# A change to a kernel

A Trainium2 kernel in raw Bass. Each change is traced through the code before it is run; then its result is given, and at the end why.

## The inputs

The reference program's inputs, by name, type and shape:

~~~text
L0_attn_x: float32 [4, 512, 128]
L0_attn_W_dq: float32 [64, 128]
L0_attn_W_uq: float32 [128, 64]
L0_attn_W_dkv: float32 [64, 128]
L0_attn_W_uk: float32 [128, 64]
L0_attn_W_uv: float32 [128, 64]
L0_attn_W_o: float32 [128, 128]
L0_ffn_router_w: float32 [128, 8]
L0_ffn_w0_kernel: float32 [8, 128, 688]
L0_ffn_w1_kernel: float32 [8, 128, 688]
L0_ffn_wo_kernel: float32 [8, 688, 128]
L1_attn_Wq: float32 [128, 128]
L1_attn_Wk: float32 [128, 128]
L1_attn_Wv: float32 [128, 128]
L1_attn_Wo: float32 [128, 128]
L1_attn_bo: float32 [128]
L1_ffn_Wr1: float32 [128, 32]
L1_ffn_br1: float32 [32]
L1_ffn_Wr2: float32 [32, 8]
L1_ffn_br2: float32 [8]
L1_ffn_Ws1: float32 [128, 512]
L1_ffn_bs1: float32 [512]
L1_ffn_Ws2: float32 [512, 128]
L1_ffn_bs2: float32 [128]
L1_ffn_We1: float32 [8, 128, 512]
L1_ffn_be1: float32 [8, 512]
L1_ffn_We2: float32 [8, 512, 128]
L1_ffn_be2: float32 [8, 128]
~~~

## The kernel

This version passes the check below. Parts that the changes do not touch are left out, as marked.

~~~python
from contextlib import ExitStack
import concourse.bass as bass
from concourse import mybir
F32 = mybir.dt.float32
F32R = mybir.dt.float32r
F16 = mybir.dt.float16
U32 = mybir.dt.uint32
I32 = mybir.dt.int32
BF16 = mybir.dt.bfloat16
ALU = mybir.AluOpType
ACT = mybir.ActivationFunctionType
AX = mybir.AxisListType.X
P = 128
BATCH, SEQ, C = 4, 512, 128
TOK = BATCH * SEQ
TILES = TOK // P
QT = SEQ // P
BLOCKS = TOK // 512
EPS = 1e-5
G, E = 8, 8
GTOK = TOK // G
CAP = (int(2.0 * GTOK / E) + 3) // 4 * 4
HID0 = 688
HCH = -(-HID0 // P)
# ... lines 25 to 29 left out
SLOTS = E * CAP
# ... lines 31 to 34 left out
SPLIT_AT = {c: [(slice(0, 2), slice(2 * HP * k, min(2 * HP * (k + 1), HAT[-1])))] for k, c in enumerate(SPLIT_STEPS)}
# ... lines 36 to 44 left out
TURN = [2, 4]
# ... lines 46 to 54 left out
STATIC = E
SLOTS1 = 256
SPARE = TOP * TOK // SLOTS1 - 1
# ... lines 58 to 62 left out
TILE_ORDER = [0, 1] + [v for n in range(6) for v in (STATIC + 2 * n, STATIC + 2 * n + 1, 2 + n)] + list(range(STATIC + 12, STATIC + SPARE))
# ... lines 64 to 72 left out
GROUPS1 = 8
# ... lines 74 to 77 left out
QUADS = NH // 4
UNITS = BATCH * QUADS
POWER_NORMS = tuple(range(2, 2 + BLOCKS)) + tuple(range(2 + BLOCKS, 2 + 2 * BLOCKS)) + (4 * BLOCKS + 2, 4 * BLOCKS + 3)
# ... lines 81 to 136 left out
    def step(self, ins):
        self.need(self.mark(ins))
# ... lines 139 to 150 left out
def program(nc, a, const, out):
    ctx = ExitStack()
    with ctx:
# ... lines 154 to 157 left out
        def over(name, under, skip, shape, dt):
            return nc.alloc_sbuf_tensor_at(name, shape, dt, offset=where[under] + skip)
# ... lines 160 to 175 left out
        X = sb("X", [P, TILES, C])
# ... lines 177 to 179 left out
        XTH = over("xt_high", "normed", 4 * TOK, [P, TOK], F32R)
# ... lines 181 to 199 left out
        at = [(2 * HW0 + HCH * C) * n for n in range(2)]
        w_f = [warena[:, o:o + 2 * HW0].rearrange("p (k h) -> p k h", k=2) for o in at]
        wo_s = [warena[:, o + 2 * HW0:o + 2 * HW0 + HCH * C].rearrange("p (c m) -> p c m", c=HCH) for o in at]
        wide = sb("wide", [P, TILES, SLOTS])
        wide_r = over("wide_r", "wide", 0, [P, TILES, SLOTS], F32R)
        cmb = sb("cmb", [P, 4, SLOTS])
        XNH = over("xn_high", "cmb", 0, [P, TILES, C], F32R)
        XNL = over("xn_low", "normed", 0, [P, TILES, C], F32R)
        XTL = over("xt_low", "cmb", 0, [P, TOK], F32R)
        wo_h = over("wo_high", "aarena", 4 * EARLY * HID1, [P, 2, HCH, C], F32R)
        w_h = over("w_high", "aarena", 4 * (EARLY * HID1 + 2 * HCH * C), [P, 2, HW0], F32R)
        ei = sb("ei", [P, E, G, CAP])
        eo = sb("eo", [P, G, E, CAP])
        ei_h = over("ei_high", "ei", 0, [P, E, G, CAP], F32R)
        w_l = [over(f"w_low{n}", "warena", 4 * o, [P, 2, HW0], F32R) for n, o in enumerate(at)]
        wo_l = [over(f"wo_low{n}", "warena", 4 * (o + 2 * HW0), [P, HCH, C], F32R) for n, o in enumerate(at)]
        hid0_f = normed[:, 0:RING0 * 512].rearrange("p (c s) -> p c s", c=RING0)
        hid0_l = over("hid0_low", "normed", 0, [P, RING0, 512], F32R)
        hid0_h = over("hid0_high", "normed", 4 * RING0 * 512, [P, RING0, 512], F32R)
# ... lines 219 to 227 left out
        u1l = over("u1_low", "u1", 0, [P, E1, HID1], F32R)
        d1l = over("d1_low", "d1", 0, [P, E1, ICH, C], F32R)
        ei_l = over("ei_low", "d1", 0, [P, E, G, CAP], F32R)
        u1h = over("u1_high", "aarena", 0, [P, E1, HID1], F32R)
        d1h = over("d1_high", "warena", 0, [P, E1, ICH, C], F32R)
        eo_f = eo[:, :, :, :].rearrange("p g e c -> p (g e c)")
        h1 = eo_f[0:RH + 1, 0:TOK]
        wide_f = wide[:, :, :].rearrange("p t s -> p (t s)")
        def wide_part(k, n):
            return wide_f[:, 1024 * k:1024 * k + n]
        hid_h = over("hid_high", "wide", 0, [P, RING, SLOTS1], F32R)
# ... lines 239 to 245 stand in the diff
        token16 = sb("token16", [P, TILES], F16)
        a16, b16 = [sb(n, [P, PAIRS1], F16) for n in ("a16", "b16")]
        y_t = over("y_turned", "ei", 0, [P, 2, ROWS1, C], F32)
        x_t = over("x_rows", "ei", 12288, [P, X_RING, ROWS1, C], F32)
        xh = over("x_high", "ei", 6144, [P, 3, SLOTS1], F32R)
        xl = over("x_low", "ei", 9216, [P, 3, SLOTS1], F32R)
        y_s = over("y_cols", "ei", 4096, [P, 2, SLOTS1], F32)
        spare_at = [("normed", 0), ("eo", 0), ("wide", 8 * RING * SLOTS1), ("eo", 8192)]
        spare_uh = [over(f"spare_uh{n}", u, o, [P, HID1], F32R) for n, (u, o) in enumerate(spare_at)]
        spare_ul = [over(f"spare_ul{n}", u, o + 2048, [P, HID1], F32R) for n, (u, o) in enumerate(spare_at)]
        spare_dh = [over(f"spare_dh{n}", u, o + 4096, [P, ICH, C], F32R) for n, (u, o) in enumerate(spare_at)]
        spare_dl = [over(f"spare_dl{n}", u, o + 6144, [P, ICH, C], F32R) for n, (u, o) in enumerate(spare_at)]
# ... lines 258 to 270 left out
        y_d = nc.dram_tensor("y_d", ((STATIC + SPARE) * SLOTS1, C), F32).ap()
        awk, at = {}, 0
        for n, rows, cols in (("dq", KVL, C), ("uq", C, KVL), ("dkv", KVL, C), ("uk", C, KVL), ("uv", C, KVL),
# ... lines 274 to 276 left out
            awk[n] = eo_f[0:rows, at:at + cols]
            at += cols
# ... lines 279 to 292 left out
        va = [eo_f[:, 512 * n:512 * n + 512].rearrange("p (t r v) -> p t r v", t=QT, r=4) for n in range(4)]
# ... lines 294 to 298 left out
        o_T = over("o_T", "nm", 0, [P, 4 * P], F32)
# ... lines 300 to 317 left out
        def experts_of(bank, at, n):
            return bank[:, at:at + n * E].rearrange("p (t e) -> p t e", e=E)
# ... lines 320 to 323 left out
        gates_p, key_p = [experts_of(B[5], n * TILES * E, TILES) for n in range(2)]
        m12_p = experts_of(B[5], 2 * TILES * E, PAIRS1)
        m1_p, m2_p = [experts_of(B[5], n * TILES * E, TILES) for n in (2, 3)]
        rest_p = experts_of(B[5], 3 * TILES * E, TILES)
        x_in, ident_in, const_in, aw_in, f0_in, f1_in, consts_up, zeros_up, x_out = [
            sem(n) for n in "x_in ident_in const_in aw_in f0_in f1_in consts_up zeros_up x_out".split()]
        vec_self, pool_self = sem("vec_self"), sem("pool_self")
        prep_ps, prep_sb = sem("prep_ps"), sem("prep_sb")
        ln = sems("ln", "var std xn xt_ps xt xl")
        split_h, split_l, d1_in = sem("split_h"), sem("split_l"), sem("d1_in")
# ... lines 334 to 340 stand in the diff
              sems("f1", F1), sems("at1", MX)]
        PH.append(dict(PH[3]))
        for half, s in enumerate(PH):
            s["half"] = half
            s["split"] = {3: 0, 5: 1}.get(half)
            s["pass"] = {0: 0, 2: 1}.get(half)
            s["pass1"] = {3: 0, 5: 1}.get(half)
        PER1 = dict(xn_out=64, ones_row=1, h1_ps=4, h1=4, logits=1, shifted=1, ex=1, m=1, ranked=1, oh=PAIRS1 // OH_CHUNK, table=1, idx=1,
                    spare=1, dlt=1, tanh=1, up=ICH * UNITS1, silu=ICH * UNITS1, hi=TILES1,
# ... lines 350 to 356 stand in the diff
            PER1[f"sw{r}"] = 64 * len(range(r, SPARE, SPARE_RING))
        def n1(s, name, n):
            return n + s["pass1"] * PER1[name]
        def projected(n):
            return EARLY_QK[n % 2] if isinstance(n, int) and n < 6 else 6
        def maxima_bank(u, g):
            return B[EARLY_ROWS[g % 2]] if isinstance(u, int) and u == 0 else B[g % 2]
        block = ctx.enter_context(nc.Block())
        x_turned = B[4][:, 0:SLOTS1]
        def head_products(queries, slot, q0, q1):
# ... lines 367 to 384 left out
        def _(sp):
            sp.dma_start(IDENT, const[:, 0:P]).then_inc(ident_in, 16)
            xv = a["L0_attn_x"].rearrange("b (t p) c -> p (b t) c", p=P)
            for q in range(4):
                sp.dma_start(X[:, 4 * q:4 * q + 4, :], xv[:, 4 * q:4 * q + 4, :]).then_inc(x_in, 16)
# ... lines 390 to 430 left out
            def mixing(s):
                with sp.Fori(0, BATCH) as i:
                    for n in range(4):
                        sp.wait_ge(s["o"], 4 * i + n + 1)
                        sp.dma_start(heads_d[bass.ds(i, 1), :, P * n:P * n + P, :].rearrange("b h p d -> p (b h) d"),
                                     o_all[:, bass.ds(4 * i + n, 1), :].rearrange("p t (h d) -> p (t h) d", h=NH))\
                          .then_inc(s["o_out"], 16)
                    sp.wait_ge(s["o_out"], 64 * i + 64)
                    rows = heads_d[bass.ds(i, 1), :, :, :].rearrange("b h s d -> (b h s d)")
                    sp.dma_start(o_rows[:, bass.ds(4 * i, 4), :], rows.rearrange("(t p c) -> p t c", p=P, c=C))\
                      .then_inc(s["rows"], 16)
            def mixture1(s):
# ... lines 443 to 456 left out
                def y_rows(v):
                    sp.wait_ge(s["taken"], n1(s, "taken", v + 1))
                    rows = slice(SLOTS1 * TILE_ORDER[v], SLOTS1 * (TILE_ORDER[v] + 1))
                    sp.dma_start(y_d[rows, :].rearrange("(s p) c -> p s c", p=P), y_t[:, v % 2, :, :])\
# ... lines 461 to 468 left out
                for v in range(TILES1):
# ... lines 470 to 473 left out
                    y_rows(v)
# ... lines 475 to 485 left out
            mixing(PH[4])
            mixture1(PH[5])
            for q in range(4):
                sp.wait_ge(PH[5]["x"], n1(PH[5], "x", q + 1))
                sp.dma_start(out.rearrange("b (t p) c -> p (b t) c", p=P)[:, 4 * q:4 * q + 4, :],
                             X[:, 4 * q:4 * q + 4, :]).then_inc(x_out, 16)
            sp.wait_ge(x_out, 64)
        @block.gpsimd
        def _(pool):
# ... lines 495 to 501 left out
            def token_low(s):
                for q in range(BLOCKS):
                    pool.wait_ge(mx0["xh"], BLOCKS * s["pass"] + q + 1)
# ... lines 505 to 514 left out
            def low_parts(s):
                def pair(i, last=False):
                    for n in range(2):
                        e = E * s["pass"] + 2 * i + n
                        for k, (rows, c) in enumerate(((HP, slice(0, HCH - 1)), (HSZ[-1], slice(HCH - 1, HCH)))):
# ... lines 520 to 525 left out
                        if not (last and n == 1):
                            gate(4 * i + 2 * n + 2, 1 - n)
                            for piece, cols in enumerate(SPLIT_AT.values()):
# ... lines 529 to 546 left out
            def inverse_root(t0, t1, part):
                pool.wait_ge(ln["var"], part)
                pool.tensor_tensor(rstd[:, t0:t1], std[:, t0:t1], neg_half[:, t0:t1], ALU.pow).then_inc(ln["std"], 1)
            def early_roots():
                for q in range(BLOCKS):
                    inverse_root(4 * q, 4 * q + 4, POWER_NORMS[q])
            def values(s):
                def fill(b, j):
                    pool.tensor_copy(va[j][:, :, :, 0:HD],
                                     vtok[:, bass.ds(4 * b, 4), 4 * HD * j:4 * HD * (j + 1)]
                                     .rearrange("p t (r d) -> p t r d", r=4)).then_inc(s["va"], 1)
                pool.wait_ge(s["v"], 4)
                for j in range(4):
                    ins = pool.memset(va[j][:, :, :, :], 0.0)
                ch.step(ins)
                for j in range(4):
                    pool.memset(va[j][:, :, :, HD:HD + 1], 1.0)
                for j in range(4):
                    fill(0, j)
                zero = pool.to_reg(0.0)
                def mask(u, x0, x1):
                    for x in range(x0, x1):
                        kt, rp = x // 2, x % 2
                        block = pt[:, kt, 2 * rp:2 * rp + 2, P * kt:P * kt + P]
                        pool.wait_ge(s["exp"], 8 * u + x + 1)
                        pool.affine_select(block, block, [[0, 2], [1, P]], ALU.is_ge, zero, base=0, channel_multiplier=-1)\
                            .then_inc(s["masked"], 1)
                mask(0, 0, 8)
                for u in range(1, UNITS - 3):
                    mask(u, 0, 3)
# ... lines 577 to 590 stand in the diff
                    pool.tensor_tensor(*head_products(q_t[:, j, :], j, NH - POOL_HEADS, NH), ALU.mult).then_inc(s["prod"], 1)
                def weigh(u, j):
                    pool.wait_ge(s["ex"], u + 1)
                    if not (isinstance(u, int) and u < 2):
                        pool.wait_ge(s["pv_free"], u - 1)
                    p4 = pr_t[:, j, :, :].unsqueeze(2).to_broadcast([P, NH, HD, NH])
                    v4 = kvT_t[:, j, 1, :, :].unsqueeze(1).to_broadcast([P, NH, HD, NH])
                    pool.tensor_tensor(pvp[:, j % 2, :].rearrange("p (q d k) -> p q d k", q=NH, d=HD), p4, v4, ALU.mult)\
                        .then_inc(s["pv"], 1)
                def step(u, j, last=False):
                    if not last:
# ... lines 602 to 607 stand in the diff
                        step(4 * i + n, n)
                for n in range(4):
                    step(12 + n, n, last=(n == 3))
                weigh(15, 3)
                inverse_root(0, TILES - QT, POWER_NORMS[-2])
                inverse_root(TILES - QT, TILES, POWER_NORMS[-1])
            def bias_row(s):
                pool.memset(h1[RH:RH + 1, :], 1.0).then_inc(s["ones_row"], 1)
            def split_weights():
                for n in range(EARLY, SPLITS):
# ... lines 618 to 629 left out
            def mixture1(s):
                if s["pass1"] == 1:
                    pool.wait_ge(ln["std"], POWER_NORMS[-1])
                    pool.wait_ge(ln["xt"], BLOCKS * s["half"] + 1)
                    bias_row(s)
                pool.wait_ge(s["idx"], n1(s, "idx", 1))
                pool.wait_ge(s["xn_out"], n1(s, "xn_out", 16 * BLOCKS))
                for v in range(STATIC + SPARE):
                    if v >= X_RING:
                        pool.wait_ge(s["xt"], n1(s, "xt", v - X_RING + 1))
                    for k in range(ROWS1):
                        at = ROWS1 * TILE_ORDER[v] + k
                        pool.indirect_dma_start(x_t[:, v % X_RING, k, :], None, xn_d[:, :],
                                                bass.IndirectOffsetOnAxis(ap=idx_u[:, at:at + 1], axis=0))\
                            .then_inc(s[f"xg{v % X_RING}"], 16)
# ... lines 645 to 657 stand in the diff
            early_roots()
            values(PH[1])
            token_low(PH[2])
            first_low(PH[2])
# ... lines 662 to 668 stand in the diff
            roots = 0
            def norm_std(t0, t1):
                nonlocal roots
                roots += 1
                while roots in POWER_NORMS:
                    roots += 1
                act.wait_ge(ln["var"], roots)
                act.activation(std[:, t0:t1], std[:, t0:t1], ACT.Sqrt).then_inc(ln["std"], 1)
            def plain_rows(s, q, bank):
                act.wait_ge(ln["xt_ps"], BLOCKS * s["half"] + q + 1)
                act.activation(XT[:, 512 * q:512 * q + 512], bank, ACT.Copy).then_inc(ln["xt"], 1)
# ... lines 680 to 695 left out
            def mixture0(s, first):
# ... lines 697 to 700 left out
                for q in range(BLOCKS):
                    act.wait_ge(ln["xn"], TILES * s["half"] + 4 * q + 4)
                    act.activation(XNH[:, 4 * q:4 * q + 4, :], XN[:, 4 * q:4 * q + 4, :], ACT.Copy).then_inc(mx0["xh"], 1)
# ... lines 704 to 762 left out
            def slots_turned(s, g):
                act.wait_ge(s["eot_ps"], g + 1)
                act.activation(ei[:, g, :, :].rearrange("p a b -> p (a b)"), B[g % 2], ACT.Copy)\
                   .then_inc(s["eot"], 1)
            def mixture1(s, f):
                def high_rows(q):
                    act.wait_ge(ln["xt_ps"], BLOCKS * s["half"] + q + 1)
                    act.activation(XTH[:, 512 * q:512 * q + 512], B[TURNED1[s["pass1"]][q]], ACT.Copy).then_inc(ln["xt"], 1)
# ... lines 771 to 824 left out
                def shared(w):
                    act.wait_ge(s["down"], n1(s, "down", w + 1))
                    act.wait_ge(s["turned"], n1(s, "turned", w - 1))
                    act.activation(y_s[:, w % 2, :], B[6 + w % 2][:, 0:SLOTS1], ACT.Identity, bias=be2c[:, E:E1])\
                       .then_inc(s["sh"], 1)
                def inputs(w):
                    act.wait_ge(s["xt"], n1(s, "xt", w + 1))
                    if w >= 3:
                        act.wait_ge(s["up"], n1(s, "up", ICH * (w - 2)))
                    act.activation(xh[:, w % 3, :], x_turned, ACT.Copy).then_inc(s["xh"], 1)
# ... lines 835 to 848 left out
            def attention(s, f, after):
# ... lines 850 to 865 left out
                def step(u, j, base, do, turned={}):
                    n = base
                    for x in range(8):
                        kt, rp = x // 2, x % 2
                        q0 = P * kt
                        act.wait_ge(s["st"], 8 * u + x + 1)
                        act.activation(pt[:, kt, 2 * rp:2 * rp + 2, q0:SEQ], pairs[1 + rp][:, :, q0:SEQ],
                                       ACT.Exp, scale=SCALE).then_inc(s["exp"], 1)
                        if x in turned:
                            plain_rows(after, turned[x], B[TURNED0[1][turned[x]]])
                        if x in (0, 4) and "a" in do:
                            hi(n, x // 4)
                            n += 1
                        if x == 1 and "o" in do:
                            act.wait_ge(s["pv"], u)
                            act.activation(osb, B[7], ACT.Copy).then_inc(s["os"], 1)
                        if x == 2 and "m" in do:
                            max_hi(n, u + 1, (j + 1) % 4)
                            n += 1
# ... lines 885 to 910 left out
                step(13, 1, 58, "mo")
                step(14, 2, 60, "mo", {4: 0, 6: 1})
                step(15, 3, 62, "o", {0: 2})
                act.wait_ge(s["pv"], UNITS)
                act.activation(osb, B[7], ACT.Copy).then_inc(s["os"], 1)
            def mixing(s):
# ... lines 917 to 928 left out
                def turned(b):
# ... lines 930 to 951 left out
                with act.Fori(0, BATCH - 2) as i:
                    for n in range(4):
                        evacuate(4 * i + n + 7, (n + 3) % 4)
                        if n == 2:
                            turned(i)
# ... lines 957 to 961 left out
                turned(BATCH - 2)
                turned(BATCH - 1)
# ... lines 964 to 968 left out
            mixing(PH[4])
            mixture1(PH[5], PH[4])
        @block.vector
        def _(dve):
# ... lines 973 to 985 left out
            def norm_stats(t0, t1):
                nonlocal parts
                for t in range(t0, t1):
                    ins = dve.bn_stats(stats[:, t, :], X[:, t, :])
# ... lines 990 to 995 left out
            def norm_apply(t0, t1, part):
                dve.wait_ge(ln["std"], part)
                if part not in POWER_NORMS:
                    ch.step(dve.reciprocal(rstd[:, t0:t1], std[:, t0:t1]))
                for t in range(t0, t1):
                    dve.tensor_scalar(XN[:, t, :], X[:, t, :], mv[:, t, 0:1], rstd[:, t:t + 1], ALU.subtract, ALU.mult)\
                       .then_inc(ln["xn"], 1)
            def low_rows(s, q):
                dve.wait_ge(ln["xt"], BLOCKS * s["half"] + q + 1)
                cols = slice(512 * q, 512 * q + 512)
                dve.tensor_tensor(XTL[:, cols], B[TURNED1[s["pass1"]][q]], XTH[:, cols].bitcast(F32), ALU.subtract)\
                   .then_inc(ln["xl"], 1)
# ... lines 1008 to 1027 left out
            def place_of(ps, one_hot, at):
                return dve.scalar_tensor_tensor(at[:, :, :], ps, 1.0, one_hot[:, :, :], ALU.add, ALU.mult)
            def mixture0(s, first):
# ... lines 1031 to 1070 left out
                def pair(i, first=False):
                    for n in range(2):
                        for c in range(HCH):
# ... lines 1074 to 1082 left out
                            if c in TURN:
                                at = 4 * i + 2 * n + TURN.index(c)
                                dve.wait_ge(s["ct_ps"], at + 1)
                                dve.tensor_copy(wide[:, bass.ds(at, 1), :].rearrange("p t s -> p (t s)"), B[5 + TURN.index(c)])\
# ... lines 1087 to 1091 left out
            def add_half(s, q, ps):
                dve.wait_ge(s["out"], q + 1)
                xq = X[:, 4 * q:4 * q + 4, :].rearrange("p t c -> p (t c)")
# ... lines 1095 to 1100 left out
            def places1(s):
# ... lines 1102 to 1113 left out
                for m, at in ((m1, m1_p), (m2, m2_p)):
                    ins = dve.tensor_tensor(at, slot, m[:, :, :], ALU.mult)
# ... lines 1116 to 1149 left out
            def products(s, u, j, heads):
# ... lines 1151 to 1153 left out
                dve.tensor_tensor(*head_products(B[2 + j % 2][:, 0:heads * HD], j, 0, heads), ALU.mult).then_inc(s["made"], 1)
# ... lines 1155 to 1180 left out
            def mixture1(s, f, after):
# ... lines 1182 to 1213 left out
                def expert_out(w):
                    dve.wait_ge(s["down"], n1(s, "down", w + 1))
                    if w >= 2:
                        dve.wait_ge(s["turned"], n1(s, "turned", w - 1))
                    if w == FIRST_SPARE:
                        dve.wait_ge(s["spare"], n1(s, "spare", 1))
                    dve.tensor_scalar(y_s[:, w % 2, :], B[6 + w % 2][:, 0:SLOTS1], bias(w), None, ALU.add).then_inc(s["ys"], 1)
                def take(w):
                    dve.wait_ge(s["turned"], n1(s, "turned", w + 1))
                    if w >= TILES1:
                        t = ROWS1 * (w - TILES1)
                        xq = X[:, t:t + ROWS1, :].rearrange("p t c -> p (t c)")
                        dve.scalar_tensor_tensor(xq, B[5][:, 0:SLOTS1], 0.5, xq, ALU.mult, ALU.add).then_inc(s["taken"], 1)
# ... lines 1227 to 1229 left out
                    dve.tensor_copy(y_t[:, w % 2, :, :].rearrange("p s c -> p (s c)"), B[5][:, 0:SLOTS1]).then_inc(s["taken"], 1)
                def inputs(w):
                    dve.wait_ge(s["xh"], n1(s, "xh", w + 1))
                    dve.tensor_tensor(xl[:, w % 3, :], x_turned, xh[:, w % 3, :].bitcast(F32), ALU.subtract).then_inc(s["xl"], 1)
                def lows(w, between):
                    for c in range(ICH):
                        if c == ICH - 1 and w < TILES1:
                            high(w)
                        low(w, c)
                        if c == 1 and between < TILES1:
# ... lines 1240 to 1250 stand in the diff
                    ins.then_inc(s["got"], 1)
                dve.wait_ge(s["tanh"], n1(s, "tanh", 1))
                dve.tensor_scalar(w1t[:, :], e2t[:, :], 0.25, 0.25, ALU.mult, ALU.add)
                ch.step(dve.tensor_scalar(w2t[:, :], e2t[:, :], -0.25, 0.25, ALU.mult, ALU.add))
                inputs(0)
                lows(0, 1)
                inputs(2)
                for w in range(UNITS1):
                    if 0 < w <= TILES1:
                        expert_out(w - 1)
# ... lines 1261 to 1270 left out
                def complete(q):
                    dve.wait_ge(s["got"], n1(s, "got", 2 * q + 2))
# ... lines 1273 to 1279 left out
                if s["pass1"] == 1:
                    complete(0)
                    for g in range(3, GROUPS1):
# ... lines 1283 to 1306 left out
            def attention(s, f):
# ... lines 1308 to 1319 left out
                def maxima(u, j, g):
                    r, blocks = MAXIMA[g]
                    dve.wait_ge(s["mx_ps"], NMAX * u + g + 1)
                    at = 0
                    for qt in blocks:
                        n = P * (qt + 1)
                        part = maxima_bank(u, g)[:, at:at + n]
                        ins = dve.tensor_tensor_reduce(part, part, CAUSAL[:, SEQ - n:SEQ], 1.0, NEG, ALU.add, ALU.max,
                                                       mx[:, j % 2, qt, r:r + 1])
                        at += n
                    ins.then_inc(s["mx"], 1)
                def heads_out(n, u):
                    dve.wait_ge(s["a_full"], n + 1)
                    if not (isinstance(u, int) and u == 0):
                        dve.wait_ge(s["heads"], u)
# ... lines 1335 to 1338 left out
                def heads_add(n, u, b, j):
# ... lines 1340 to 1342 left out
                    xs = X[:, bass.ds(4 * b, 4), cols]
                    dve.tensor_tensor(xs, xs, o4, ALU.add).then_inc(s["heads"], 1)
                def step(u, b, j, base, do, stats_of={}, apply_to={}):
                    n = base
                    for x in range(8):
                        if "b" in do:
                            maxima(u + 2, (j + 2) % 4, MAX_FIRST[x])
                        if x == 7 and "o" in do:
                            heads_add(n - 1, u - 1, b if j else b - 1, (j + 3) % 4)
                        if x in (1, 5) and "a" in do:
                            split(n, u + 3, (j + 3) % 4, x // 4)
                            n += 1
                        if x == 3 and "m" in do:
                            max_lo(n, u + 1, (j + 1) % 4)
# ... lines 1357 to 1364 stand in the diff
                            apply(apply_to[x])
                        if x == 6 and "o" in do:
                            heads_out(n, u - 1)
                            n += 1
                        if "b" in do and x in MAX_SECOND:
                            maxima(u + 2, (j + 2) % 4, MAX_SECOND[x])
                dve.sem_inc(s["mx"], 1)
                def block(q):
                    add_half(f, q, B[OUT0[f["pass"]][q]])
                    norm_stats(4 * q, 4 * q + 4)
# ... lines 1375 to 1393 left out
                block(3)
                first_maxima(4, 6)
                apply(3)
                first_maxima(6, 8)
                split(4, 2, 2, 0)
                split(5, 2, 2, 1)
                first_maxima(8, NMAX)
                max_lo(6, 0, 0)
                for g in range(NMAX):
                    maxima(1, 1, g)
# ... lines 1404 to 1413 stand in the diff
                dve.wait_ge(s["heads"], UNITS)
                norm_stats(done, TILES)
                norm_apply(done, TILES, parts)
            def mixing(s, after):
                def step(u, j, score=True, exps=True, out=True):
                    summed = ch.n
                    if score:
                        products(s, u, j, NH - POOL_HEADS)
                    if exps:
                        dve.wait_ge(s["sc_ps"], u)
                        scores = B[4 + (j + 1) % 2][:, 0:NH * NH].rearrange("p (q k) -> p q k", q=NH)
                        last = (j + 3) % 4
                        top_of = ch.mark(dve.tensor_reduce(hmax[:, last, :], scores, AX, ALU.max))
                    ch.need(summed)
                    inverse = ch.mark(dve.reciprocal(hrec[:, (j + 2) % 4, :], hsum[:, (j + 2) % 4, :]))
                    if exps:
                        ch.need(top_of)
                        m3 = hmax[:, last, :].unsqueeze(2).to_broadcast([P, NH, NH])
                        dve.tensor_tensor(sc_t[:, last, :, :], scores, m3, ALU.subtract).then_inc(s["sub"], 1)
                    outputs(s, u - 2, (j + 2) % 4)
                    ch.need(inverse)
                    divide(s, u - 2, (j + 2) % 4)
                    if exps:
                        totals(s, u - 1, last)
                def add_out(b):
                    dve.wait_ge(s["out_ps"], b + 1)
                    xq = X[:, bass.ds(4 * b, 4), :].rearrange("p t c -> p (t c)")
                    dve.tensor_tensor(xq, B[7], xq, ALU.add).then_inc(s["x"], 1)
                dve.wait_ge(ln["xt"], BLOCKS * s["half"] + 2)
# ... lines 1443 to 1470 left out
            mixing(PH[4], PH[5])
            mixture1(PH[5], PH[4], None)
        @block.tensor
        def _(pe):
# ... lines 1475 to 1496 left out
            def norm(s):
                for t in range(TILES):
                    pe.wait_ge(ln["xn"], TILES * s["half"] + t + 1)
                    if t % 4 == 0 and t >= 8:
                        pe.wait_ge(ln["xt"], BLOCKS * s["half"] + t // 4 - 1)
                        if s["split"] is not None:
                            pe.wait_ge(ln["xl"], BLOCKS * s["split"] + t // 4 - 1)
# ... lines 1504 to 1508 left out
            def parts(out, wh, wl, xh, xl, start=True, stop=True):
                pe.matmul(out, wh, xh, start=start, stop=False)
                pe.matmul(out, wh, xl, start=False, stop=False)
                return pe.matmul(out, wl, xh, start=False, stop=stop)
            def block_logits(s, q):
                bank = B[LOGITS0[s["pass"]]]
                ready = max(q, 1) if s["pass"] else q
                pe.wait_ge(ln["xt"], BLOCKS * s["half"] + ready + 1)
# ... lines 1517 to 1519 left out
            def mixture0(s, first):
# ... lines 1521 to 1527 left out
                else:
                    busy(12, B[7])
                    pe.wait_ge(ln["xt"], BLOCKS * s["half"] + BLOCKS - 1)
                    turn_rows(s, BLOCKS - 1, B[TURNED0[1][BLOCKS - 1]])
                block_logits(s, BLOCKS - 1).then_inc(s["logits"], 1)
                if not first:
                    busy(8, B[7])
# ... lines 1535 to 1618 left out
            def combine(s, g):
# ... lines 1620 to 1622 left out
                for t in (2 * g, 2 * g + 1):
                    for ep in range(EP):
                        ins = pe.matmul(B[OUT0[s["pass"]][t // 4]][:, P * (t % 4):P * (t % 4) + P],
                                        wide[:, t, P * ep:P * ep + P],
                                        ei[:, g, :, :].rearrange("p a b -> p (a b)")[:, P * ep:P * ep + P],
# ... lines 1628 to 1635 left out
            def mixture1(s, f):
                def turn_block(q):
                    turn_rows(s, q, B[TURNED1[s["pass1"]][q]])
                def first_hidden(q):
                    pe.wait_ge(ln["xt"], BLOCKS * s["half"] + q + 1)
                    pe.wait_ge(ln["xl"], BLOCKS * s["split"] + q + 1)
# ... lines 1642 to 1670 left out
                else:
                    bias_product(f, BATCH - 1)
                    busy(12)
# ... lines 1674 to 1684 left out
                busy(6, B[2])
# ... lines 1686 to 1688 left out
                def inputs(w, c):
# ... lines 1690 to 1692 left out
                    if c == 0:
                        pe.wait_ge(s["xh"], n1(s, "xh", w + 1))
                        pe.wait_ge(s["xl"], n1(s, "xl", w + 1))
                    return xh[:, w % 3, :], xl[:, w % 3, :]
# ... lines 1697 to 1712 left out
                def y_ready(w):
                    if w < TILES1:
                        pe.wait_ge(s["ys"], n1(s, "ys", w + 1))
                    else:
                        pe.wait_ge(s["sh"], n1(s, "sh", w - TILES1 + 1))
# ... lines 1718 to 1733 left out
                def turn(w):
                    y_ready(w)
                    if w > 0:
                        pe.wait_ge(s["taken"], n1(s, "taken", w))
                    for k in range(ROWS1):
                        ins = pe.transpose(B[5][:, P * k:P * k + P], y_s[:, w % 2, P * k:P * k + P], IDENT)
                    ins.then_inc(s["turned"], 1)
                def turn_in(w):
# ... lines 1742 to 1745 left out
                    else:
                        pe.wait_ge(s["xl"], n1(s, "xl", w))
                    for k in range(ROWS1):
                        ins = pe.transpose(x_turned[:, P * k:P * k + P], x_t[:, r, k, :], IDENT)
                    ins.then_inc(s["xt"], 1)
                def rank():
                    pe.wait_ge(s["m"], n1(s, "m", 1))
                    pe.matmul(ranks, upper_b[:, :], m_b[:, :, :], start=True, stop=False, skip_group_check=True)
                    for t in range(TILES):
                        later = m_b[:, t, :].unsqueeze(1).to_broadcast([P, TILES - t, E])
                        ins = pe.matmul(ranks[:, t + 1:TILES + 1, :], ones_b[:, :], later, start=False, stop=(t == TILES - 1),
# ... lines 1757 to 1766 stand in the diff
                                    skip_group_check=True)
                ins.then_inc(s["table"], 1)
                busy(10)
                pe.wait_ge(split_l, SPLITS)
                turn_in(0)
                for c in range(ICH):
                    up(0, c)
                    if c % 2:
                        turn_in(1 + c // 2)
                for w in range(UNITS1):
# ... lines 1777 to 1785 left out
            def busy(n, bank=B[6]):
                for _ in range(n):
                    pe.matmul(bank, ident_b[:, :], ident_b[:, :].unsqueeze(1).to_broadcast([P, 4, P]), start=True, stop=True)
            def attention(s, f, after):
                def turn_block(q):
                    if q > 0:
                        pe.wait_ge(ln["xt"], BLOCKS * s["half"] + q)
# ... lines 1793 to 1812 left out
                def rows_scores(u, j, g):
# ... lines 1814 to 1816 left out
                    at = 0
                    for qt in blocks:
                        hi_k = P * (qt + 1)
                        ins = pe.matmul(bank[:, at:at + hi_k], qs[j][h, P * qt:P * qt + P],
                                        ks[j][h, 0:hi_k], start=True, stop=True, skip_group_check=True)
                        at += hi_k
# ... lines 1823 to 1842 left out
                def weigh(u, j, kt, q0, q1):
                    if kt == 0 and q0 == 0:
                        pe.wait_ge(s["va"], u + 1)
# ... lines 1846 to 1848 left out
                    for r in range(4):
                        ins = pe.matmul(B[7][32 * r:32 * r + 32, q0:q1], va[j][:, kt, r, :], pt[:, kt, r, q0:q1],
# ... lines 1851 to 1853 left out
                def step(u, b, j, base, do, turns={}, routed={}):
                    n = base
                    pe.wait_ge(s["a_free"], base)
                    pe.wait_ge(s["nm_dma"], 32 * (u + 1))
                    for x in range(8):
                        scores(u, j, x, (u + 2, (j + 2) % 4, MAX_FIRST[x]) if "b" in do else None)
                        if x == 0 and "a" in do:
                            project(n, b + 1 if j else b, (j + 3) % 4, 0)
                            n += 1
                        if x == 2 and "m" in do:
                            max_rows(n, u + 1, (j + 1) % 4)
                            n += 1
                        if x == 4 and "a" in do:
                            project(n, b + 1 if j else b, (j + 3) % 4, 1)
                            n += 1
                        if x == 6 and "o" in do:
                            heads_turn(n, u - 1)
                            n += 1
                        if "b" in do and x in MAX_SECOND:
                            rows(u + 2, (j + 2) % 4, MAX_SECOND[x])
                        if x < 2 and "o" in do:
                            weigh(u - 1, (j + 3) % 4, *WEIGH_LAST[x])
                        if x > 2:
                            weigh(u, j, *WEIGH[x - 3])
                        if x in turns:
                            if turns[x] == 2:
                                pe.wait_ge(ln["xt"], BLOCKS * after["half"] + 1)
                            turn_rows(after, turns[x], B[TURNED0[1][turns[x]]])
                        if x in routed:
                            block_logits(after, routed[x])
# ... lines 1884 to 1889 left out
                def values(q):
                    pe.wait_ge(ln["xt"], BLOCKS * s["half"] + q + 1)
# ... lines 1892 to 1903 left out
                pe.wait_ge(ln["xt"], BLOCKS * s["half"] + 1)
# ... lines 1905 to 1929 left out
                for g in range(0, NMAX, 2):
# ... lines 1931 to 1933 left out
                    busy(4)
                busy(8)
                pe.wait_ge(s["v"], 4)
                step(0, 0, 0, 7, "abm")
                with pe.Fori(0, 3) as i:
                    for n in range(4):
                        step(4 * i + 1 + n, i + (1 + n) // 4, (1 + n) % 4, 10 + 16 * i + 4 * n, "abmo")
                step(13, 3, 1, 58, "bmo")
                step(14, 3, 2, 60, "mo", turns={3: 0, 5: 1, 7: 2})
                step(15, 3, 3, 62, "o", routed={1: 0, 3: 1, 5: 2})
                for x in range(2):
                    weigh(UNITS - 1, 3, *WEIGH_LAST[x])
                heads_turn(63, UNITS - 1)
# ... lines 1947 to 1962 left out
            def mixing(s):
                def project(b):
                    bias_product(s, b)
                    rows_turn(s, b)
                    products(s, b)
                def queries(t):
                    pe.wait_ge(ln["xt"], BLOCKS * s["half"] + t // 4 + 1)
                    if t >= 2:
                        pe.wait_ge(s["qkv"], t - 1)
                        pe.wait_ge(s["made"], t - 1)
                    pe.matmul(B[2 + t % 2][:, 0:3 * C], xt_tile(t), wqkv[:, :], start=True, stop=True)\
                      .then_inc(s["qkv_ps"], 1)
                def scores(u):
                    if u >= 2:
                        pe.wait_ge(s["prod"], u - 1)
                    pe.wait_ge(s["made"], u + 1)
                    if u >= 2:
                        pe.wait_ge(s["sub"], u - 1)
                    p4 = prod[:, u % 2, :].rearrange("p (q d k) -> p q d k", q=NH, d=HD)
                    for d in range(HD):
                        ins = pe.matmul(B[4 + u % 2][:, 0:NH * NH], IDENT, p4[:, :, d, :], start=(d == 0), stop=(d == HD - 1))
                    ins.then_inc(s["sc_ps"], 1)
                turn_rows(s, 0, B[MIXED[0]])
                queries(0)
                queries(1)
                turn_rows(s, 1, B[MIXED[1]])
                for u in range(TILES):
                    if u + 2 < TILES:
                        queries(u + 2)
                    if u == 3:
                        pe.wait_ge(ln["xt"], BLOCKS * s["half"] + 3)
                        turn_rows(s, 3, B[MIXED[3]])
                    scores(u)
                    if u == 1:
                        turn_rows(s, 2, B[MIXED[2]])
                    if u in (7, 11):
                        if u == 7:
                            pe.wait_ge(ln["xt"], BLOCKS * s["half"] + BLOCKS)
                        project((u - 7) // 4)
                project(BATCH - 2)
# ... lines 2003 to 2006 left out
            mixing(PH[4])
# ... lines 2008 to 2029 left out
~~~

## The check

Each version is built for the chip and then run in the instruction-level simulator with its race detector on. The run must end, and the outputs must be finite and agree with the reference within bounds. A version can fail by a data race, a semaphore race, a deadlock, NaN or inf, wrong values, a read of memory that it has not written, or a refusal by the build. The simulator fills memory that was never written with NaN and refuses most reads of bytes that still belong to an earlier tile. The race detector takes semaphore waits and drains, with what follows from them, as order. Queue order serves between TensorE's matmuls and transposes, except in the row-tile case below; on another engine it does not order a compute instruction's write after an earlier compute instruction's read, whatever the distance. It also counts as data races, when nothing orders them, two engines on one PSUM bank and 32-partition quadrant, reads included; two matmuls from different row tiles of one tiling mode into one bank and quadrant; and two Pool instructions in which different Q7 cores both read or both write the same 16 partitions, the cores being counted from each operand's start partition. A wait on an engine's compute instruction covers its earlier compute instructions. Most reads of SBUF or PSUM bytes last written under another tensor's name are refused, padding included.

## Change 1, to the kernel above

~~~diff
--- before.py
+++ after.py
@@ -239,7 +239,7 @@
         hid_f = over("hid_full", "wide", 4 * RING * SLOTS1, [P, RING, SLOTS1], F32)
         hid_l = over("hid_low", "wide", 4 * RING * SLOTS1, [P, RING, SLOTS1], F32R)
         ei_f = ei[:, :, :, :].rearrange("p e g c -> p (e g c)")
-        yk = over("y_rows", "ei", 8192, [P, 4, 4, C], F32)
+        yk = [over(f"y_rows{n}", u, at, [P, 4, 4, C], F32) for n, (u, at) in enumerate((("ei", 8192), ("wide", 24576)))]
         oh_b = over("slot_in", "ei", 0, [P, PAIRS1 // OH_CHUNK, P, OH_CHUNK], F16)
         oh_a = over("slot_block", "ei", 8192, [P, PAIRS1 // OH_CHUNK, TABLE, OH_CHUNK], F16)
         cols16 = sb("cols16", [P, P, OH_CHUNK], F16)
@@ -334,7 +334,7 @@
         mx0 = sems("mx0", "xh xlo w_in0 w_in1 wo_in0 wo_in1 wh wl oh ol m1 p1 m1c p2 gates gt cmb el hh rest")
         F0 = ("logits shifted ex disp disp_ps up gelu hid down eo eot_ps eot ct_ps ct out x")
         F1 = ("xn_out ones_row h1_ps h1 logits shifted ex m ranked oh table idx spare dlt tanh up silu hi rest down "
-              "sh xg0 xg1 xg2 xg3 xt xh xl ys turned taken y_out0 y_out1 sw0 sw1 sw2 sw3 yg0 yg1 yg2 yg3 got x")
+              "sh xg0 xg1 xg2 xg3 xt xh xl ys turned taken y_out0 y_out1 sw0 sw1 sw2 sw3 yg0 yg1 yg2 yg3 yg4 yg5 yg6 yg7 got x")
         AT = ("v_ps v va a_full a_hi a_free mx_ps mx nm_hi nm nm_dma st exp masked pv os heads")
         MX = "qkv_ps qkv prod made sc_ps sub ex pv_free pv o o_out rows ot_ps ot out_ps x"
         PH = [sems("f0a", F0), sems("at0", AT), sems("f0b", F0),
@@ -350,7 +350,7 @@
                     rest=ICH * UNITS1, down=UNITS1, sh=UNITS1 - TILES1, xt=STATIC + SPARE, xh=STATIC + SPARE, xl=STATIC + SPARE,
                     ys=STATIC + SPARE, turned=UNITS1, taken=UNITS1,
                     y_out0=16 * -(-(STATIC + SPARE) // 2), y_out1=16 * ((STATIC + SPARE) // 2),
-                    yg0=128, yg1=128, yg2=128, yg3=128, got=GROUPS1, x=BLOCKS)
+                    yg0=64, yg1=64, yg2=64, yg3=64, yg4=64, yg5=64, yg6=64, yg7=64, got=GROUPS1, x=BLOCKS)
         for r in range(X_RING):
             PER1[f"xg{r}"] = 16 * ROWS1 * len(range(r, STATIC + SPARE, X_RING))
         for r in range(SPARE_RING):
@@ -577,14 +577,16 @@
                     pool.wait_ge(s["pv"], u)
                     fill((u - 1) // 4 + 1, (u - 1) % 4)
                     mask(u, 3, 8)
-                mask(UNITS - 3, 0, 3)
-                for q in range(BLOCKS - 1):
-                    mask(UNITS - 3, 3 + 2 * q, min(5 + 2 * q, 8))
-                    inverse_root(4 * q, 4 * q + 4, POWER_NORMS[BLOCKS + q])
-                mask(UNITS - 2, 0, 8)
+                    if u in (7, 11):
+                        q = u // 4 - 1
+                        inverse_root(4 * q, 4 * q + 4, POWER_NORMS[BLOCKS + q])
+                mask(UNITS - 3, 0, 8)
+                mask(UNITS - 2, 0, 3)
+                inverse_root(8, 12, POWER_NORMS[BLOCKS + 2])
+                mask(UNITS - 2, 3, 8)
                 mask(UNITS - 1, 0, 8)
                 inverse_root(TILES - QT, TILES, POWER_NORMS[2 * BLOCKS - 1])
-            def mixing(s):
+            def mixing(s, f):
                 def products(u, j):
                     pool.wait_ge(s["qkv"], u + 1)
                     pool.wait_ge(s["sc_ps"], u - 1)
@@ -602,6 +604,8 @@
                         products(u + 1, (j + 1) % 4)
                     weigh(u - 1, (j + 3) % 4)
                 for u in range(1, 4):
+                    if u == 2:
+                        pool.wait_ge(f["got"], n1(f, "got", GROUPS1))
                     step(u, u)
                 with pool.Fori(1, BATCH - 1) as i:
                     for n in range(4):
@@ -645,13 +649,11 @@
                 pool.wait_ge(s["y_out0"], n1(s, "y_out0", 16 * -(-(STATIC + SPARE) // 2)))
                 pool.wait_ge(s["y_out1"], n1(s, "y_out1", 16 * ((STATIC + SPARE) // 2)))
                 for g in range(GROUPS1):
-                    if g >= 4:
-                        pool.wait_ge(s["got"], n1(s, "got", g - 3))
                     for n in range(4):
                         col = TILES * (n % 2) + 2 * g + n // 2
-                        pool.indirect_dma_start(yk[:, g % 4, n, :], None, y_d[:, :],
+                        pool.indirect_dma_start(yk[g // 4][:, g % 4, n, :], None, y_d[:, :],
                                                 bass.IndirectOffsetOnAxis(ap=pos_u[:, col:col + 1], axis=0))\
-                            .then_inc(s[f"yg{g % 4}"], 16)
+                            .then_inc(s[f"yg{g}"], 16)
             token_low(PH[0])
             first_low(PH[0])
             low_parts(PH[0])
@@ -662,7 +664,7 @@
             low_parts(PH[2])
             split_weights()
             mixture1(PH[3])
-            mixing(PH[4])
+            mixing(PH[4], PH[3])
             mixture1(PH[5])
         @block.scalar
         def _(act):
@@ -1240,11 +1242,11 @@
                             inputs(between)
                 def gathered(g):
                     dve.wait_ge(s["taken"], n1(s, "taken", TILES1 + g + 1))
-                    dve.wait_ge(s[f"yg{g % 4}"], n1(s, f"yg{g % 4}", 64 * (g // 4 + 1)))
+                    dve.wait_ge(s[f"yg{g}"], n1(s, f"yg{g}", 64))
                     for k, w in enumerate((w1t, w2t)):
                         for n in range(2):
                             t = 2 * g + n
-                            ins = dve.scalar_tensor_tensor(X[:, t, :], yk[:, g % 4, 2 * n + k, :], w[:, t:t + 1], X[:, t, :],
+                            ins = dve.scalar_tensor_tensor(X[:, t, :], yk[g // 4][:, g % 4, 2 * n + k, :], w[:, t:t + 1], X[:, t, :],
                                                            ALU.mult, ALU.add)
                         if k == 0:
                             ch.step(ins)
@@ -1357,8 +1359,7 @@
                             n += 1
                         if x in stats_of:
                             q = stats_of[x]
-                            if q == 0:
-                                dve.wait_ge(s["heads"], 12)
+                            dve.wait_ge(s["heads"], 4 * q + 4)
                             norm_stats(4 * q, 4 * q + 4)
                             block_part[q] = parts
                         if x in apply_to:
@@ -1404,10 +1405,12 @@
                 step(0, 0, 0, 7, "abm")
                 for i in range(3):
                     for n in range(4):
-                        step(4 * i + 1 + n, i + (1 + n) // 4, (1 + n) % 4, 10 + 16 * i + 4 * n, "abmo")
+                        step(4 * i + 1 + n, i + (1 + n) // 4, (1 + n) % 4, 10 + 16 * i + 4 * n, "abmo",
+                             stats_of={3: i - 1} if i and n == 1 else {})
                 done = TILES - QT
-                step(13, 3, 1, 58, "bmo", stats_of={1: 0, 3: 1, 5: 2})
-                step(14, 3, 2, 60, "mo", apply_to={0: 0, 1: 1, 2: 2})
+                step(13, 3, 1, 58, "bmo")
+                dve.wait_ge(s["va"], 16)
+                step(14, 3, 2, 60, "mo", stats_of={0: 2}, apply_to={1: 0, 2: 1, 4: 2})
                 step(15, 3, 3, 62, "o")
                 heads_out(63, UNITS - 1)
                 heads_add(63, UNITS - 1, 3, 3)
@@ -1757,10 +1760,9 @@
                                         skip_group_check=True)
                     ins.then_inc(s["ranked"], 1)
                 rank()
+                busy(10)
                 for n in range(PAIRS1):
                     if n % OH_CHUNK == 0:
-                        if n > 0:
-                            busy(4)
                         pe.wait_ge(s["oh"], n1(s, "oh", n // OH_CHUNK + 1))
                     chunk, k = n // OH_CHUNK, n % OH_CHUNK
                     ins = pe.matmul(table, oh_b[:, chunk, :, k], oh_a[:, chunk, :, k], start=(n == 0), stop=(n == PAIRS1 - 1),
~~~

### Trace

1. Hunks in order.
- `yk` becomes two `[P,4,4,C]` F32 views: ei+8192 and wide+24576, 8192 bytes each.
- Semaphores yg4 to yg7 are added, and PER1 for each yg goes from 128 to 64.
- Pool `values`: the roots for blocks 0 and 1 move to u=7 and u=11. Block 2's root moves inside `mask(UNITS - 2, ...)`.
- Pool `mixing(s, f)` gains a wait on `f["got"]` at u==2.
- Pool gathers lose the `got` wait and use `yk[g // 4]` and `yg{g}`. The call becomes `mixing(PH[4], PH[3])`.
- DVE `gathered` follows the new names.
- DVE attention: `stats_of` waits `heads >= 4*q+4`. Stats move to steps 6, 10 and 14, applies to x=1, 2, 4 of step 14, and a `va >= 16` wait is added.
- PE: `busy(4)` between one-hot chunks goes, and `busy(10)` on B[6] comes right after `rank()`.

2. Size and legality. TOK=2048, G=8 and GTOK=256 give CAP=64 and SLOTS=512. `wide` is 16*512*4 = 32768 bytes per partition, so 24576+8192 ends exactly at its end. `ei` is 8*8*64*4 = 16384, so 8192+8192 also ends at its end. Both are SBUF. The gather writes each slice under the name that DVE reads. Group 5 writes `yk[1][:,1,n,:]` and DVE reads `yk[1][:,1,2*n+k,:]`. Column n maps to k=n%2 and tile n//2, and `col = TILES*(n%2)+2*g+n//2` picks `pos_u` with that k and tile. The read at n=1, k=0 uses row 2, which the gather loop filled with n=2: k=0, tile 1. The indices agree.

3. Can the gather into wide+24576 hit bytes still used by shared units? hid_h starts at 0 and hid_f at 4*RING*SLOTS1; together they take 2048*RING bytes. Behind them `("wide", 8 * RING * SLOTS1)` holds a spare set whose last piece starts 6144 further on. The printed piece offsets make 2048-byte pieces, a set of 8192, so the set fits only if 2048*RING <= 24576. The hidden ring therefore ends at or below yk[1].
The spare set may touch yk[1] if RING is large. Its last reader is the product of a tile below STATIC+SPARE = 8+15 = 23. The gathers wait `y_out0` and `y_out1` to their full counts. Each y_out follows `taken`, which follows `turned`, `ys` and `down`. Those reads are done.

4. Pass counts. Pass 0 puts 4 gathers * 16 = 64 on each yg, and DVE waits 64. Pass 1 waits 64+64=128 and the total is 128. Each semaphore carries one group per pass, so no later group can fill an earlier wait. Pass 1 increments must come after the pass 0 wait: Pool waits `got >= 8` in mixing before `mixture1(PH[5])`, and that count is raised by DVE after `gathered(7)`. The same wait orders pass 1's writes of both yk buffers after pass 0's reads.

5. Does the `got` wait deadlock? Pool reaches u==2 with all 32 gathers issued. `gathered(7)` needs `taken` 31 and yg7, neither produced by Pool mixing. f is PH[3], pass1=0, so the value is 8 and it arrives.

6. Is anything of mixing stored at wide+24576 and written before `gathered(4..7)` read it? `products(2)` and `weigh(0)` on Pool run before the new wait. The first needs `qkv`, which can begin once block 0 is normalised. The places of `prod`, `q_t` and `pvp` stand in left-out lines, so this stays an unseen risk. Products 2 needs `sc_ps >= 1`, hence DVE's `made`, and `weigh(0)` needs `ex >= 1`, hence DVE's `sub`. The printed DVE program calls mixing after mixture1.

7. Stats timing on DVE. `heads_add(u-1)` runs at x=7 of step u.
- Step 6, x=3: step 5 added unit 4, so heads=5, and 4 is asked. Batch 0 is units 0 to 3: complete.
- Step 10: heads=9, and 8 is asked.
- Step 14, x=0: heads=13, and 12 is asked.
Each read of X follows its writer by a semaphore. The same wait covers the old applies that read `mv`. The loop is Python `range`, so `isinstance` and `parts` work. The order of parts stays 6, 7, 8, 9.

8. Pool roots. At u=7 Pool waits `var >= 6`, raised in DVE step 6 after x=3. DVE step 6 needs PE and ACT of steps up to 6, whose masks (0..7) Pool has already issued. u=11 waits part 7 from step 10 in the same way. Pool writes `rstd` after `var`, which follows DVE's earlier `rstd` reads. All of 6 to 9 are incremented by Pool in order, so `ln["std"]` stays unambiguous.

9. Part 8 and step 14. Pool does `mask(14,0,3)`, needing exp 8*14+3=115, then waits `var >= 8` from DVE x=0. DVE's x=0 comes after `va >= 16`. fill gives 4 at start plus one for each u=1..12, exactly 16, the last needing `pv >= 12`, which PE produces in step 12. DVE meets part 8 first at x=4. PE's scores for x=0..2 of step 14 need `a_free` 60 and `nm_dma`, both from step 13's work. ACT's exps follow. PE's `weigh(13, ...)` needs masks of 13, already done. No cycle. PE turns block 0 at x=3, with apply at x=1 before it; block 2 turns at x=7, with apply at x=4.

10. Why `va`? Roots 6 and 7 no longer follow all the fills, so their `ln["std"]` counts no longer order every `vtok` read before the writes of XN. `va >= 16` supplies precisely that order, whether or not the two share bytes, before apply(0).

11. Mask order. Mask 13 is now whole, then 14 split 0-3 and 3-8, then 15. Values `8*u+x+1` stay ascending and `masked` counts are unchanged. All Pool operands here start at partition 0, so the Q7 cores keep their own partitions.

12. PE `busy(10)`. Earlier the first `busy(4)` followed `oh >= 1`; now ten writes of B[6] come before that wait, while DVE reads `ranks`. If `ranks` were in B[6] this would be a bank conflict with wrong ranks besides. The bank is in a left-out line. Old `busy(4)` ran inside the table accumulation with `start=True`, so `table` is not in B[6]. The printed DVE scratch of this stage (`gates_p`, `m12_p`, `rest_p`) is in B[5]. Logits readers are covered by `m >= 1` in `rank()`. Nothing printed places a live reader on B[6]; the risk remains open but unproven.

13. Semaphore total. The lists give about 154 with the four additions, against the 256 on the core, of which some are reserved.

14. Weighing. No printed line yields a fault. Ranked risks: `busy(10)` on B[6] against an unseen `ranks`, then an unseen mixing buffer over wide+24576. The riskiest printed access is the gather into `yk[1]`, closed by the full `y_out0`/`y_out1` waits before it and `got >= 8` after it. The forecast is a pass.

Verdict before the run: it passes the check (chance of passing: 73 in 100).

### Result

The version passed the check.

## Why change 1 passed

A near version failed with a semaphore race:

~~~text
SemaphoreRace: DVE (I-6786) waits for semaphore $228 f1_yg0 >= 64, which can be met by Pool (I-2090) (incremented it to 16), Pool (I-2093) (incremented it to 32), Pool (I-2096) (incremented it to 48), Pool (I-2099) (incremented it to 64) and also by Pool (I-2138) (incremented it to 80), Pool (I-2141) (incremented it to 96), Pool (I-2144) (incremented it to 112), Pool (I-2147) (incremented it to 128): on hardware the wait may pass after either.
~~~

From that version to this one:

~~~diff
--- before.py
+++ after.py
@@ -335,5 +335,5 @@
         F0 = ("logits shifted ex disp disp_ps up gelu hid down eo eot_ps eot ct_ps ct out x")
         F1 = ("xn_out ones_row h1_ps h1 logits shifted ex m ranked oh table idx spare dlt tanh up silu hi rest down "
-              "sh xg0 xg1 xg2 xg3 xt xh xl ys turned taken y_out0 y_out1 sw0 sw1 sw2 sw3 yg0 yg1 yg2 yg3 got x")
+              "sh xg0 xg1 xg2 xg3 xt xh xl ys turned taken y_out0 y_out1 sw0 sw1 sw2 sw3 yg0 yg1 yg2 yg3 yg4 yg5 yg6 yg7 got x")
         AT = ("v_ps v va a_full a_hi a_free mx_ps mx nm_hi nm nm_dma st exp masked pv os heads")
         MX = "qkv_ps qkv prod made sc_ps sub ex pv_free pv o o_out rows ot_ps ot out_ps x"
@@ -351,5 +351,5 @@
                     ys=STATIC + SPARE, turned=UNITS1, taken=UNITS1,
                     y_out0=16 * -(-(STATIC + SPARE) // 2), y_out1=16 * ((STATIC + SPARE) // 2),
-                    yg0=128, yg1=128, yg2=128, yg3=128, got=GROUPS1, x=BLOCKS)
+                    yg0=64, yg1=64, yg2=64, yg3=64, yg4=64, yg5=64, yg6=64, yg7=64, got=GROUPS1, x=BLOCKS)
         for r in range(X_RING):
             PER1[f"xg{r}"] = 16 * ROWS1 * len(range(r, STATIC + SPARE, X_RING))
@@ -654,5 +654,5 @@
                         pool.indirect_dma_start(yk[g // 4][:, g % 4, n, :], None, y_d[:, :],
                                                 bass.IndirectOffsetOnAxis(ap=pos_u[:, col:col + 1], axis=0))\
-                            .then_inc(s[f"yg{g % 4}"], 16)
+                            .then_inc(s[f"yg{g}"], 16)
             token_low(PH[0])
             first_low(PH[0])
@@ -1243,5 +1243,5 @@
                 def gathered(g):
                     dve.wait_ge(s["taken"], n1(s, "taken", TILES1 + g + 1))
-                    dve.wait_ge(s[f"yg{g % 4}"], n1(s, f"yg{g % 4}", 64 * (g // 4 + 1)))
+                    dve.wait_ge(s[f"yg{g}"], n1(s, f"yg{g}", 64))
                     for k, w in enumerate((w1t, w2t)):
                         for n in range(2):
~~~

It could most easily have broken at the completion counts of the final gathers. The change removes `pool.wait_ge(s["got"], n1(s, "got", g - 3))`, so Pool may issue group 4 before DVE has passed its wait for group 0.

In the near version both groups raise `s[f"yg{g % 4}"]`. Group 0 brings `f1_yg0` to 64, and group 4 takes it from 64 to 128, in steps of 16. The message names exactly these two sets against DVE's wait for 64. A wait for 64 could then pass on a mixture of both groups' increments, as the DMA page warns for two DMAs in flight on one semaphore.

In the kernel before the change, the removed `got` wait prevented this: group 4 was issued only after DVE had finished group 0.

This version keeps it right with `.then_inc(s[f"yg{g}"], 16)` and the matching wait `n1(s, f"yg{g}", 64)`. Each semaphore gets 4 × 16 = 64 per pass, which is why PER1 is 64. The second pass waits for 128. Its increments stay behind `pool.wait_ge(f["got"], n1(f, "got", GROUPS1))`, a wait for 8 in Pool's `mixing`. The two `yk` views keep the data of all eight groups apart. The rule comes from the message; the DMA page supports it.

The trace in hindsight. The forecast was right. Step 4 decided it: one group per semaphore and pass, waits of 64 and 128, with `got` at 8 between the passes. The recounts hold: 154 semaphores, 16 fills, heads 5, 9 and 13 against waits of 4, 8 and 12, and `taken` 31.

Step 6 says "the printed DVE program calls mixing after mixture1", but the call for PH[3] is left out, so that order was assumed. The places of the mixing buffers and of `ranks`, doubted in steps 6 and 12, also rest on left-out lines. The pass settles both doubts for the checker, not for the chip. Step 4 did not say that the removed `got` wait had guarded the shared counts.

To carry over. When a wait that throttles a ring of DMAs is removed, check that every group now able to be in flight together with another, and waited for separately from it, has its own completion semaphore as well as its own buffer. Then check that per-pass totals match and that a wait still separates one pass from the next.
